# Separate semaphore for the last low-half split of the hidden activations in the second FFN pass

A Trainium2 kernel in raw Bass, reviewed for correctness before it was run.

## The reference

~~~python
import numpy as np
import jax
import jax.numpy as jnp
def _softmax(x, axis=-1):
    return jax.nn.softmax(x, axis=axis)
def _gelu(x):
    return jax.nn.gelu(x, approximate=True)
def _silu(x):
    return jax.nn.silu(x)
def _sigmoid(x):
    return jax.nn.sigmoid(x)
def _layernorm(x, axis=-1, eps=1e-05):
    m = jnp.mean(x, axis=axis, keepdims=True)
    v = jnp.var(x, axis=axis, keepdims=True)
    return (x - m) / jnp.sqrt(v + eps)
def _scatter_add(tgt, idx, src, axis=0):
    return tgt.at[idx].add(src)
def _segment_sum(src, seg, n):
    return jax.ops.segment_sum(src, seg, n)
kernel_name = 'mk_macaron_d1_jaxref_r8_d968ab'
def setup_inputs(seed: int=0):
    np.random.seed(seed)
    _w = jnp.asarray
    def _L0_attn_setup():
        import jax, jax.numpy as jnp
        import numpy as np
        D_MODEL = 128
        N_HEADS = 4
        N_KV_HEADS = 2
        HEAD_DIM = D_MODEL // N_HEADS
        N_REP = N_HEADS // N_KV_HEADS
        EPS_RMS = 1e-06
        EPS_NORM = 1e-12
        def _rmsnorm(x, w):
            var = jnp.mean(jnp.square(x), axis=-1, keepdims=True)
            return x * jax.lax.rsqrt(var + EPS_RMS) * w
        def _l2norm(x):
            n = jnp.sqrt(jnp.sum(jnp.square(x), axis=-1, keepdims=True))
            return x / jnp.maximum(n, EPS_NORM)
        key = jax.random.key(seed)
        ks = jax.random.split(key, 8)
        B, L = (2, 512)
        s = 0.02
        return {'x': jax.random.normal(ks[0], (B, L, D_MODEL), dtype=jnp.float32), 'norm_w': jnp.ones((D_MODEL,), dtype=jnp.float32), 'Wq': jax.random.normal(ks[1], (D_MODEL, N_HEADS * HEAD_DIM), dtype=jnp.float32) * s, 'Wk': jax.random.normal(ks[2], (D_MODEL, N_KV_HEADS * HEAD_DIM), dtype=jnp.float32) * s, 'Wv': jax.random.normal(ks[3], (D_MODEL, N_KV_HEADS * HEAD_DIM), dtype=jnp.float32) * s, 'Wo': jax.random.normal(ks[4], (N_HEADS * HEAD_DIM, D_MODEL), dtype=jnp.float32) * s, 'gate': jnp.asarray(0.1, dtype=jnp.float32), 'log_temperature': jnp.asarray(np.log(10.0), dtype=jnp.float32)}
    _L0_attn_in = _L0_attn_setup()
    def _L0_ffn_setup():
        import jax, jax.numpy as jnp
        import numpy as np
        DIM = 128
        HIDDEN = 384
        SCALE = 1.0 / 127.0
        def _dequant(w_int, dtype):
            return w_int.astype(dtype) * jnp.asarray(SCALE, dtype)
        key = jax.random.key(seed)
        k_x, k_g, k_u, k_d = jax.random.split(key, 4)
        x = jax.random.normal(k_x, (4, 256, DIM), dtype=jnp.float32)
        w_gate = jax.random.randint(k_g, (HIDDEN, DIM), -127, 128, dtype=jnp.int32)
        w_up = jax.random.randint(k_u, (HIDDEN, DIM), -127, 128, dtype=jnp.int32)
        w_down = jax.random.randint(k_d, (DIM, HIDDEN), -127, 128, dtype=jnp.int32)
        return {'x': x, 'w_gate': w_gate, 'w_up': w_up, 'w_down': w_down}
    _L0_ffn_in = _L0_ffn_setup()
    _d = {'L0_attn_x': _L0_attn_in['x'], 'L0_attn_norm_w': _L0_attn_in['norm_w'], 'L0_attn_Wq': _L0_attn_in['Wq'], 'L0_attn_Wk': _L0_attn_in['Wk'], 'L0_attn_Wv': _L0_attn_in['Wv'], 'L0_attn_Wo': _L0_attn_in['Wo'], 'L0_attn_gate': _L0_attn_in['gate'], 'L0_attn_log_temperature': _L0_attn_in['log_temperature'], 'L0_ffn_w_gate': _L0_ffn_in['w_gate'], 'L0_ffn_w_up': _L0_ffn_in['w_up'], 'L0_ffn_w_down': _L0_ffn_in['w_down']}
    _x0 = _d['L0_attn_x']
    _d['L0_attn_x'] = jax.random.normal(jax.random.fold_in(jax.random.key(seed), 1), (8, 1024, 128), dtype=_x0.dtype)
    del _x0
    return _d
def reference(L0_attn_x, L0_attn_norm_w, L0_attn_Wq, L0_attn_Wk, L0_attn_Wv, L0_attn_Wo, L0_attn_gate, L0_attn_log_temperature, L0_ffn_w_gate, L0_ffn_w_up, L0_ffn_w_down):
    def _L0_attn_ref(x, norm_w, Wq, Wk, Wv, Wo, gate, log_temperature):
        import jax, jax.numpy as jnp
        import numpy as np
        D_MODEL = 128
        N_HEADS = 4
        N_KV_HEADS = 2
        HEAD_DIM = D_MODEL // N_HEADS
        N_REP = N_HEADS // N_KV_HEADS
        EPS_RMS = 1e-06
        EPS_NORM = 1e-12
        def _rmsnorm(x, w):
            var = jnp.mean(jnp.square(x), axis=-1, keepdims=True)
            return x * jax.lax.rsqrt(var + EPS_RMS) * w
        def _l2norm(x):
            n = jnp.sqrt(jnp.sum(jnp.square(x), axis=-1, keepdims=True))
            return x / jnp.maximum(n, EPS_NORM)
        B, L, D = x.shape
        h = _rmsnorm(x, norm_w)
        q = (h @ Wq).reshape(B, L, N_HEADS, HEAD_DIM).transpose(0, 2, 1, 3)
        k = (h @ Wk).reshape(B, L, N_KV_HEADS, HEAD_DIM).transpose(0, 2, 1, 3)
        v = (h @ Wv).reshape(B, L, N_KV_HEADS, HEAD_DIM).transpose(0, 2, 1, 3)
        if N_REP > 1:
            k = jnp.repeat(k, N_REP, axis=1)
            v = jnp.repeat(v, N_REP, axis=1)
        q = _l2norm(q)
        k = _l2norm(k)
        scale = jnp.exp(log_temperature)
        attn = jnp.einsum('bhqd,bhkd->bhqk', q, k) * scale
        causal = jnp.tril(jnp.ones((L, L), dtype=bool))
        attn = jnp.where(causal, attn, -jnp.inf)
        attn = jax.nn.softmax(attn, axis=-1)
        out = jnp.einsum('bhqk,bhkd->bhqd', attn, v).transpose(0, 2, 1, 3).reshape(B, L, D)
        out = out @ Wo
        return x + gate * out
    def _L0_ffn_ref(x, w_gate, w_up, w_down):
        import jax, jax.numpy as jnp
        import numpy as np
        DIM = 128
        HIDDEN = 384
        SCALE = 1.0 / 127.0
        def _dequant(w_int, dtype):
            return w_int.astype(dtype) * jnp.asarray(SCALE, dtype)
        wg = _dequant(w_gate, x.dtype)
        wu = _dequant(w_up, x.dtype)
        wd = _dequant(w_down, x.dtype)
        gate = jnp.einsum('bsd,hd->bsh', x, wg)
        up = jnp.einsum('bsd,hd->bsh', x, wu)
        h = jax.nn.silu(gate) * up
        return jnp.einsum('bsh,dh->bsd', h, wd)
    x = L0_attn_x
    x = x + 0.5 * _L0_ffn_ref(_layernorm(x, axis=-1), L0_ffn_w_gate, L0_ffn_w_up, L0_ffn_w_down)
    x = x + _L0_attn_ref(_layernorm(x, axis=-1), L0_attn_norm_w, L0_attn_Wq, L0_attn_Wk, L0_attn_Wv, L0_attn_Wo, L0_attn_gate, L0_attn_log_temperature)
    x = x + 0.5 * _L0_ffn_ref(_layernorm(x, axis=-1), L0_ffn_w_gate, L0_ffn_w_up, L0_ffn_w_down)
    return x
_drawn_inputs = setup_inputs
def setup_inputs(seed=0):
    import zlib
    import numpy as np
    out = dict(_drawn_inputs(seed))
    spreads = {'L0_attn_norm_w': (1.0, 0.6)}
    factors = {'L0_attn_Wq': 64.0, 'L0_attn_Wk': 64.0, 'L0_attn_Wv': 64.0, 'L0_attn_Wo': 64.0}
    for name, (base, spread) in spreads.items():
        noise = np.random.default_rng([zlib.crc32(name.encode()), seed]).standard_normal(out[name].shape)
        drawn = base * np.exp(spread * noise) if base else spread * noise
        out[name] = jnp.asarray(drawn.astype(out[name].dtype))
    for name, factor in factors.items():
        out[name] = (out[name] * factor).astype(out[name].dtype)
    return out
~~~

## The kernel before

This version failed with a semaphore race:

~~~text
SemaphoreRace: DVE (I-5141) increments semaphore 136:s_hl from 31 to 32 and is not ordered after PE (I-10334)'s wait for it >= 31, which can be met by Pool (I-1113) (incremented it to 31) and also by this update: on hardware the wait may pass after either.
~~~

Parts that the change does not touch are left out, as marked.

~~~python
import concourse.bass as bass
from concourse import mybir
from contextlib import ExitStack
dt = mybir.dt
ALU = mybir.AluOpType
ACT = mybir.ActivationFunctionType
AXX = mybir.AxisListType.X
def macaron_kernel(nc, x, norm_w, wq, wk, wv, wo, gate, log_temp, w_gate, w_up, w_down, out):
    f32, f16, bf16, i32 = dt.float32, dt.float16, dt.bfloat16, dt.int32
    P = 128
    B, L, D = x.shape
    HID = w_gate.shape[0]
    NJ = HID // P
    DQ, DK = wq.shape[1], wk.shape[1]
    HD = 32
    NH, NKV = DQ // HD, DK // HD
    NQK = NH + NKV
    TPC = 4
    CH = TPC * P
    NT = B * L // P
    NC = NT // TPC
    TPB = L // P
    QCS = L // CH
    LN_EPS, RMS_EPS, L2_MIN = 1e-5, 1e-6, 1e-12
    QSCALE = 64.0
    HOT = 32.0
    MASKED = -3e38
    xt = x.rearrange("b l d -> (b l) d").rearrange("(t p) d -> p t d", p=P)
    ot = out.rearrange("b l d -> (b l) d").rearrange("(t p) d -> p t d", p=P)
    ctx = ExitStack()
    with ctx:
        def sb(name, shape, d=f32):
            return ctx.enter_context(nc.sbuf_tensor(name, shape, d))
        def sem(name):
            return ctx.enter_context(nc.semaphore(name))
        X = sb("X", [P, NT, D])
        ident16 = sb("ident16", [P, P], f16)
        ident32 = sb("ident32", [P, P])
        causal = sb("causal", [P, P], bf16)
        ones32 = sb("ones32", [P, HD])
        eps_ln = sb("eps_ln", [P, 2, TPC])
        eps_rms = sb("eps_rms", [P, TPC])
        one = sb("one", [P, TPC])
        minus = sb("minus", [P, 2, TPC])
        nhalf = sb("nhalf", [P, 2, TPC])
        w_int = sb("w_int", [P, 3 * NJ, P], i32)
        w_flt = sb("w_flt", [P, 3 * NJ, P])
        w_nat = sb("w_nat", [P, 2, 3 * NJ, P], f16)
        WT = sb("WT", [P, 2, 3 * NJ, P], f16)
        qkvo = sb("qkvo", [P, DQ + 2 * DK + D])
        QKVO = sb("QKVO", [P, 2, DQ + 2 * DK + D], f16)
        NQKV = DQ + 2 * DK
        normw = sb("normw", [P, 1])
        colmax = sb("colmax", [P, 5])
        m4 = sb("m4", [4, 4])
        pw = sb("pw", [P, 4])
        ipw = sb("ipw", [P, 4])
        lo1 = sb("lo1", [1, 1])
        warm = sb("warm", [P, 1])
        loflag = sb("loflag", [1, 1], i32)
        hotflag = sb("hotflag", [1, 1], i32)
        k_silu = sb("k_silu", [P, 1])
        k_isilu = sb("k_isilu", [P, 1])
        k_ffn = sb("k_ffn", [P, 1])
        k_lim = sb("k_lim", [P, 1])
        k_exp = sb("k_exp", [P, 1])
        k_wo = sb("k_wo", [P, 1])
        gate_t = sb("gate_t", [P, 1])
        lt_t = sb("lt_t", [P, 1])
        bns = sb("bns", [P, TPC, 6])
        MV = sb("MV", [P, NC, TPC, 2])
        RS, NB = [sb(n, [P, NC, TPC]) for n in ("RS", "NB")]
        NE = 10
        XN = [sb(f"XN{i}", [P, TPC, P]) for i in range(2)]
        XT = [sb(f"XT{i}", [P, 2, CH], f16) for i in range(2)]
        w_words = w_int.rearrange("p j n -> p (j n)")
        XS = [w_words[:, i * CH:(i + 1) * CH].bitcast(f16).rearrange("p (s t n) -> p s t n", s=2, t=TPC)
              for i in range(2)]
        NW = 1
        WD = sb("WD", [P, NW, P])
        SG = sb("SG", [P, NJ, CH])
        H = [sb(f"H{i}", [P, NJ, CH]) for i in range(2)]
        CUT = CH
        HH = [sb(f"HH{i}", [P, NJ * CH - CUT], f16) for i in range(2)]
        HL = [sb(f"HL{i}", [P, NJ * CH - CUT], f16) for i in range(2)]
        abns = sb("abns", [P, TPC, 6])
        AMV4 = sb("AMV", [P, 4, TPC, 2])
        AMV = [AMV4[:, i, :, :] for i in range(4)]
        AN = [sb(f"AN{i}", [P, TPC, P]) for i in range(2)]
        AS = [sb(f"AS{i}", [P, 2, TPC, P], f16) for i in range(2)]
        AXT = [sb(f"AXT{i}", [P, 2, CH], f16) for i in range(2)]
        RF4 = sb("RF", [P, 2, 4, TPC])
        FV, FT = [sb(n, [P, 2, 2, TPC]) for n in ("FV", "FT")]
        A4, B4 = [sb(n, [P, 4, TPC]) for n in ("A1", "B1")]
        rv, RMS = [[RF4[:, i, j, :] for j in range(4)] for i in range(2)]
        A1, B1 = [[v[:, j, :] for j in range(4)] for v in (A4, B4)]
        SQ = sb("SQ", [P, TPC, NQK * HD])
        SS2 = sb("SS", [P, 2, TPC, NQK])
        R2 = sb("R", [P, 2, TPC, NQK])
        RT = sb("RT", [P, 2, TPC, NQK])
        SS = [SS2[:, i, :, :] for i in range(2)]
        R = [R2[:, i, :, :] for i in range(2)]
        QN = [sb(f"QN{i}", [P, TPC, NQK, HD]) for i in range(2)]
        ST = [sb(f"ST{i}", [P, NQK, TPC, 4, HD], f16) for i in range(2)]
        QKT = [sb(f"QKT{i}", [P, QCS, NQK, CH], f16) for i in range(2)]
        V = [sb(f"V{i}", [P, TPB, NQKV]) for i in range(2)]
        PT = [sb(f"PT{i}", [P, NH, CH]) for i in range(2)]
        PVS = sb("PVS", [P, 2, CH])
        RD = sb("RD", [P, CH])
        MX = sb("MX", [P, 2, TPC, NH])
        MN = sb("MN", [P, TPC, NH])
        bridge = sb("bridge", [P, 1])
        ON = sb("ON", [P, CH])
        OH = sb("OH", [P, CH], f16)
        OL = sb("OL", [P, CH], f16)
        ps = ctx.enter_context(nc.psum_tensor("ps", [P, 8, CH], f32))
        bank = [ps[:, 2 * i:2 * i + 2, :] for i in range(4)]
        G, U = ps[:, 0:NJ, :], ps[:, NJ:2 * NJ, :]
        XP = bank[3][:, 0, :]
        DN = bank[3][:, 1, :].rearrange("p (t d) -> p t d", t=TPC)
        SCORES = bank[0:2]
        PVD = bank[2][:, :, :]
        MB = [bank[3][:, i, :] for i in range(2)]
        w_bank = [ps[:, 6, :], ps[:, 7, :], ps[:, 6, :], ps[:, 7, :], ps[:, 6, :]]
        w_parts = [(0, NJ), (NJ, 2 * NJ), (2 * NJ, 3 * NJ), (3 * NJ, 3 * NJ + 8), (3 * NJ + 8, 6 * NJ)]
        loads = [(0, 1), (1, 2)] + [(c, c + 2) for c in range(2, NC, 2)]
        s_xin = [sem(f"s_xin{i}") for i in range(len(loads))]
        s_w = [sem(f"s_w{i}") for i in range(3)]
        s_lt, s_gate_in = sem("s_lt"), sem("s_gate_in")
        s_low, s_wtl = sem("s_low"), sem("s_wtl")
        (s_cast, s_wo_in, s_one, s_wready, s_wprep, s_wt, s_wpe, s_kact, s_const, s_hot) = [sem("s_" + n) for n in (
            "cast", "wo_in", "one", "wready", "wprep", "wt", "wpe", "kact", "const", "hot")]
        (s_stat, s_rstd, s_xn, s_xh, s_xl, s_gate, s_up, s_silu, s_h, s_hh, s_hl, s_dn,
         s_res, s_out, s_wd) = [sem("s_" + n) for n in (
            "stat", "rstd", "xn", "xh", "xl", "gate", "up", "silu", "h", "hh", "hl", "dn",
            "res", "out", "wd")]
        (a_stat, a_rstd, a_coef, a_xn, a_y, a_xh, a_xl, a_sq, a_ss, a_inv, a_qn, a_hi, a_h2, a_lo, a_full,
         a_free, a_cp, a_s, a_exp, a_pv, a_pvc, a_rd, a_on, a_oh, a_ol, a_mx, a_last) = [sem("a_" + n) for n in (
            "stat", "rstd", "coef", "xn", "y", "xh", "xl", "sq", "ss", "inv", "qn", "hi", "h2", "lo",
            "full", "free", "cp", "s", "exp", "pv", "pvc", "rd", "on", "oh", "ol", "mx", "last")]
        s_half = sem("s_half")
        a_xh0, a_fac = sem("a_xh0"), sem("a_fac")
        d_f, d_x, d_t, d_u = [[sem(f"{n}{i}") for i in range(2)] for n in ("d_f", "d_x", "d_t", "d_u")]
        w16 = WT[:, :, :, :].rearrange("p s j n -> p (s j) n")
        def w_part(r):
            lo, hi = w_parts[r]
            return w_bank[r].bitcast(f16).rearrange("p (j n) -> p j n", n=P)[:, 0:hi - lo, :]
        block = ctx.enter_context(nc.Block())
        def drive(eng, step, n, head, tail):
            for i in range(head):
                step(i, i)
            with eng.Fori(0, (n - head - tail) // 2) as it:
                for u in range(2):
                    step(head + u, it * 2 + (head + u))
            for i in range(n - tail, n):
                step(i, i)
        def pipeline(eng, ops, early=(), after={}, loop=False, end=0):
            lo, hi = min(o for o, _ in ops), max(o for o, _ in ops)
            first, last = 8 - lo, NC - hi - 2 - end
            first += (last - first) % 2
            def step(k, c):
                for off, op in ops:
                    if 0 <= k + off < NC and (op, k + off) not in early:
                        op(k + off, c + off)
            def single(i):
                step(i, i)
                if i in after:
                    after[i]()
            if not loop:
                for i in range(-hi, NC - lo):
                    single(i)
                return
            for i in range(-hi, first):
                single(i)
            with eng.Fori(0, (last - first) // 2) as it:
                for u in range(2):
                    step(first + u, it * 2 + (first + u))
            for i in range(last, NC - lo):
                single(i)
        def tiles(c):
            return X[:, bass.ds(c * TPC, TPC), :] if not isinstance(c, int) else \
                X[:, c * TPC:(c + 1) * TPC, :]
        def tile(c, t):
            if isinstance(c, int):
                return X[:, c * TPC + t, :]
            return X[:, bass.ds(c * TPC + t, 1), :].rearrange("p t d -> p (t d)")
        def o_norm(e, m, first=False):
            e.wait_ge(a_pvc, 2 * m + 2)
            if not first:
                e.wait_ge(a_ol, m)
            e.reciprocal(RD[:, :], PVS[:, 1, :]).then_inc(a_rd, 1)
            e.wait_ge(a_rd, m + 1)
            e.tensor_tensor(ON[:, :], PVS[:, 0, :], RD[:, :], ALU.mult).then_inc(a_on, 1)
        def last_pv_out(e):
            e.wait_ge(a_pv, B * NG)
            e.wait_ge(a_on, 2 * B - 1)
            for i in range(2):
                e.tensor_copy(PVS[:, i, :], PVD[:, i, :]).then_inc(a_pvc, 1)
        def last_norm(e):
            m = 2 * B - 1
            e.wait_ge(a_rd, m + 1)
            e.tensor_tensor(ON[:, :], PVS[:, 0, :], RD[:, :], ALU.mult).then_inc(a_on, 1)
        def last_split(e):
            m = 2 * B - 1
            e.wait_ge(a_on, m + 1)
            e.tensor_copy(OH[:, :], ON[:, :]).then_inc(a_oh, 1)
            e.wait_ge(a_oh, m + 1)
            e.tensor_tensor(OL[:, :], ON[:, :], OH[:, :], ALU.subtract).then_inc(a_ol, 1)
        def last_reciprocal(e, half):
            m = 2 * B - 1
            cols = slice(half * CH // 2, (half + 1) * CH // 2)
            e.wait_ge(a_pvc, 2 * m + 2)
            e.wait_ge(a_ol, m)
            i = e.reciprocal(RD[:, cols], PVS[:, 1, cols])
            if half:
                i.then_inc(a_rd, 1)
        def o_hi(e, m):
            e.wait_ge(a_on, m + 1)
            e.activation(OH[:, :], ON[:, :], ACT.Copy).then_inc(a_oh, 1)
        def o_lo(e, m):
            e.wait_ge(a_oh, m + 1)
            e.tensor_tensor(OL[:, :], ON[:, :], OH[:, :], ALU.subtract).then_inc(a_ol, 1)
        def group(g):
            ph, c = divmod(g, NC)
            return [0, 1, 2, 2, 3, 4][c] if g < 6 else 2 + c // 2 if not ph else NC // 2 + 2 + c // 2
        def loaded(e, c):
            for i, (lo, hi) in enumerate(loads):
                if lo <= c < hi:
                    e.wait_ge(s_xin[i], 16)
        def hidden_16(k):
            return H[k % 2].rearrange("p j n -> p (j n)")[:, CUT:]
        def ffn_dve(e, ph, only=None, after={}, between={}):
            def stats(k, c):
                if ph == 0:
                    loaded(e, c)
                g = c + NC * ph
                if g:
                    e.wait_ge(s_stat, 2 * g)
                for t in range(TPC):
                    i = e.bn_stats(bns[:, t, :], tile(c, t))
                i.then_inc(s_stat, 1)
            def aggregate(k, c):
                e.wait_ge(s_stat, 2 * (c + NC * ph) + 1)
                if ph:
                    e.wait_ge(s_rstd, 3 * group(NC))
                for t in range(TPC):
                    i = e.bn_aggr(MV[:, c, t, :], bns[:, t, :])
                i.then_inc(s_stat, 1)
            def moments(k, c):
                stats(k, c)
                aggregate(k, c)
            def hidden(k, c):
                g = c + NC * ph
                e.wait_ge(s_silu, g + 1)
                e.wait_ge(s_up, g + 1)
                if k >= 2 or ph:
                    e.wait_ge(s_dn, g - 1)
                e.scalar_tensor_tensor(H[k % 2][:, :, :], SG[:, :, :], k_isilu[:, 0:1], U,
                                       ALU.mult, ALU.mult).then_inc(s_h, 1)
            def residual(k, c):
                if ph and k in (NC - 3, NC - 2):
                    return
                if ph and k == NC - 1:
                    for half in range(2):
                        residual_of(c, DN, 2 * half, 2 * half + 2)
                    return
                residual_of(c, DN)
            def residual_of(c, dn, lo=0, hi=TPC):
                e.wait_ge(s_dn, c + NC * ph + 1)
                x_ = tiles(c)[:, lo:hi, :]
                e.scalar_tensor_tensor(x_, dn[:, lo:hi, :], k_ffn[:, 0:1], x_, ALU.mult, ALU.add).then_inc(s_res, 1)
            def amid(k, c):
                if k in between:
                    between[k]()
            def last_h_hi(k, c):
                if ph and k == NC - 2:
                    e.wait_ge(s_h, c + NC * ph + 1)
                    e.tensor_copy(HH[k % 2][:, :], hidden_16(k)).then_inc(s_hh, 1)
            def last_h_lo(k, c):
                if ph and k == NC - 1:
                    residual_of(c - 2, DN)
                    e.wait_ge(s_hh, c + NC * ph + 1)
                    e.tensor_tensor(HL[k % 2][:, :], hidden_16(k), HH[k % 2][:, :], ALU.subtract)\
                        .then_inc(s_hl, 1)
                    residual_of(c - 1, XP.rearrange("p (t d) -> p t d", t=TPC))
            def last_wo_out(k, c):
                if ph and k == 8:
                    e.wait_ge(a_last, 1)
                    e.scalar_tensor_tensor(tiles(2 * B - 1), XP.rearrange("p (t d) -> p t d", t=TPC),
                                           k_wo[:, 0:1], tiles(2 * B - 1), ALU.mult, ALU.add)\
                        .then_inc(a_last, 1)
            def x_lo(k, c):
                e.wait_ge(s_xl, c)
                e.wait_ge(s_xh, c + 1)
                e.tensor_tensor(XS[k % 2][:, 1, :, :], XN[k % 2][:, :, :], XS[k % 2][:, 0, :, :],
                                ALU.subtract).then_inc(s_xl, 1)
            if only is not None:
                ops = dict(stats=stats, aggregate=aggregate, moments=moments, hidden=hidden, x_lo=x_lo)
                for name, c in only:
                    ops[name](c, c)
                return
            early = [(op, c) for c in range(NE if ph else 4)
                     for op in (stats, aggregate)]
            early += [(hidden, 0)]
            pipeline(e, [(0, hidden), (0, last_h_hi), (0, amid), (6, stats), (0, last_wo_out), (-1, residual), (6, aggregate), (0, last_h_lo)],
                     early, after)
        def ffn_pool(e, ph, only=None, after={}, between={}):
            def rstd(k, c, n=2):
                g = c + NC * ph
                r = 3 * group(g)
                var, mean = MV[:, c:c + n, :, 1], MV[:, c:c + n, :, 0]
                rs, nb = RS[:, c:c + n, :], NB[:, c:c + n, :]
                e.wait_ge(s_stat, 2 * (g + n))
                if ph:
                    e.wait_ge(s_xn, NC)
                e.tensor_tensor(nb, mean, minus[:, 0:n, :], ALU.mult)
                e.tensor_tensor(rs, var, eps_ln[:, 0:n, :], ALU.add).then_inc(s_rstd, 1)
                e.wait_ge(s_rstd, r + 1)
                e.tensor_tensor(rs, rs, nhalf[:, 0:n, :], ALU.pow).then_inc(s_rstd, 1)
                e.wait_ge(s_rstd, r + 2)
                e.tensor_tensor(nb, nb, rs, ALU.mult).then_inc(s_rstd, 1)
            def rstd_first(k, c):
                rstd(k, c, 1)
            def rstd_pair(k, c):
                if not ph and c in (4, 5):
                    rstd(k, c, 1)
                elif c % 2 == 0:
                    rstd(k, c)
            def x_hi(k, c):
                g = c + NC * ph
                e.wait_ge(s_xn, g + 1)
                e.wait_ge(d_f[k % 2], (g - k % 2) * 8)
                e.tensor_copy(XS[k % 2][:, 0, :, :], XN[k % 2][:, :, :]).then_inc(s_xh, 1)
            def x_lo(k, c):
                e.wait_ge(s_xh, c + NC * ph + 1)
                if not ph and k == 2:
                    e.wait_ge(s_xl, 2)
                e.tensor_tensor(XS[k % 2][:, 1, :, :], XN[k % 2][:, :, :], XS[k % 2][:, 0, :, :],
                                ALU.subtract).then_inc(s_xl, 1)
            def h_lo(k, c):
                if ph and k == NC - 1:
                    return
                e.wait_ge(s_hh, c + NC * ph + 1)
                e.tensor_tensor(HL[k % 2][:, :], hidden_16(k), HH[k % 2][:, :], ALU.subtract)\
                    .then_inc(s_hl, 1)
            def amid(k, c):
                if k in between:
                    between[k]()
            if only is not None:
                ops = dict(rstd=rstd, rstd_first=rstd_first, x_hi=x_hi, x_lo=x_lo)
                for name, c in only:
                    ops[name](c, c)
                return
            early = [(rstd_pair, 0), (x_lo, 0), (x_lo, 1)]
            if ph:
                early = [(rstd_pair, c) for c in range(6)] + [(x_lo, c) for c in range(3)]
            pipeline(e, [(3, x_lo), (0, amid), (0, h_lo), (5, rstd_pair)], early, after)
        def ffn_act(e, ph, only=None, between={}):
            def normalise(k, c):
                g = c + NC * ph
                e.wait_ge(s_rstd, 3 * group(g) + 3)
                if k >= 2 or ph:
                    e.wait_ge(s_xl, g - 1)
                for t in range(TPC):
                    i = e.activation(XN[k % 2][:, t, :], tile(c, t), ACT.Identity,
                                     bias=NB[:, c, t:t + 1], scale=RS[:, c, t:t + 1])
                i.then_inc(s_xn, 1)
            def x_hi(k, c):
                g = c + NC * ph
                e.wait_ge(s_xn, g + 1)
                if k >= 2 or ph:
                    e.wait_ge(d_f[k % 2], (g - k % 2) * 8)
                if ph and k == 3:
                    e.wait_ge(s_xl, g)
                e.activation(XS[k % 2][:, 0, :, :], XN[k % 2][:, :, :], ACT.Copy).then_inc(s_xh, 1)
            def silu(k, c):
                g = c + NC * ph
                e.wait_ge(s_gate, g + 1)
                if k >= 1 or ph:
                    e.wait_ge(s_h, g)
                e.activation(SG[:, :, :], G, ACT.Silu, scale=k_silu[:, 0:1]).then_inc(s_silu, 1)
            def h_hi(k, c):
                if ph and k == NC - 2:
                    return
                e.wait_ge(s_h, c + NC * ph + 1)
                e.activation(HH[k % 2][:, :], hidden_16(k), ACT.Copy).then_inc(s_hh, 1)
            def amid(k, c):
                if k in between:
                    between[k]()
            if only is not None:
                ops = dict(normalise=normalise, x_hi=x_hi, silu=silu)
                for name, c in only:
                    ops[name](c, c)
                return
            early = [(normalise, 0), (normalise, 1), (x_hi, 0), (x_hi, 1), (silu, 0)]
            if ph:
                early += [(normalise, 2), (x_hi, 2)]
            pipeline(e, [(0, silu), (3, normalise), (3, x_hi), (0, amid),
                         (0, h_hi)],
                     early)
        def ffn_pe(e, ph, low, only=None, after={}, banks_read=None):
            def products(k, w, out):
                passes = [(0, 0), (0, 1)] + [(1, 0)] * low
                for j in range(NJ):
                    for a, (wp, xp) in enumerate(passes):
                        i = e.matmul(out[:, j, :], WT[:, wp, w * NJ + j, :], XT[k % 2][:, xp, :],
                                     start=a == 0, stop=a == len(passes) - 1)
                return i
            def gate_(k, c):
                g = c + NC * ph
                e.wait_ge(d_f[k % 2], (g - k % 2) * 8 + 16)
                if k >= 1 or ph:
                    e.wait_ge(s_silu, g)
                if ph == 0 and k == 0:
                    e.wait_ge(s_wt, 1)
                    if low:
                        e.wait_ge(s_wtl, 3)
                if ph and k == 0:
                    e.wait_ge(a_exp, 2 * NG * B)
                products(k, 0, G).then_inc(s_gate, 1)
            def up(k, c):
                g = c + NC * ph
                if k >= 1 or ph:
                    e.wait_ge(s_h, g)
                if ph == 0 and k == 0:
                    e.wait_ge(s_wt, 2)
                if ph and k == 0:
                    e.wait_ge(a_pvc, 4 * B)
                products(k, 1, U).then_inc(s_up, 1)
                if ph and k == NC - 1:
                    down_of(k - 2, c - 2)
            def down(k, c):
                if not (ph and k == NC - 3):
                    down_of(k, c)
            def down_of(k, c):
                g = c + NC * ph
                e.wait_ge(s_h, g + 1)
                if ph and k == 0:
                    banks_read()
                if ph and k == NC - 2:
                    e.wait_ge(a_last, 2)
                elif ph and k == NC - 1:
                    e.wait_ge(s_res, g - 1)
                elif k >= 1 or ph:
                    e.wait_ge(s_res, g)
                dn = XP.rearrange("p (t d) -> p t d", t=TPC) if ph and k == NC - 2 else DN
                if ph == 0 and k == 0:
                    e.wait_ge(s_wtl, 1)
                    e.wait_ge(s_wd, 1)
                full = [(t, j) for j in range(NW) for t in range(TPC) if j * CH + t * P < CUT]
                split = [(t, j) for j in range(NJ) for t in range(TPC) if j * CH + t * P >= CUT]
                for n, (t, j) in enumerate(full):
                    e.matmul(dn[:, t, :], H[k % 2][:, j, t * P:(t + 1) * P], WD[:, j, :],
                             start=n == 0, stop=False, skip_group_check=True)
                for hp, wp in [(0, 0), (0, 1)][:1 + low] + [(1, 0)]:
                    if hp:
                        e.wait_ge(s_hl, g + 1)
                    elif not wp:
                        e.wait_ge(s_hh, g + 1)
                    for t, j in split:
                        o = j * CH + t * P - CUT
                        i = e.matmul(dn[:, t, :], (HH, HL)[hp][k % 2][:, o:o + P],
                                     WT[:, wp, 2 * NJ + j, :], start=False, stop=hp == 1,
                                     skip_group_check=True)
                i.then_inc(s_dn, 1)
            def last_wo(k, c):
                if ph and 4 <= k < 8:
                    if k == 4:
                        e.wait_ge(a_ol, 2 * B)
                    i = project(e, XP, (k - 4,))
                    if k == 7:
                        i.then_inc(a_last, 1)
            if only is not None:
                ops = dict(gate=gate_, up=up)
                for name, c in only:
                    ops[name](c, c)
                return
            early = [(gate_, 0)] if ph else [(gate_, 0), (up, 0)]
            pipeline(e, [(1, gate_), (-1, down), (0, last_wo), (1, up)], early, after, True, 0 if ph else 2)
        def project(e, dst, ts=range(TPC)):
            for t in ts:
                for a, (o_, wp) in enumerate([(OH, 0), (OL, 0), (OH, 1)]):
                    i_ = e.matmul(dst[:, t * P:(t + 1) * P], o_[:, t * P:(t + 1) * P],
                                  QKVO[:, wp, NQKV:], start=a == 0, stop=a == 2)
            return i_
        groups = [(qc, i) for qc in range(QCS) for i in range(TPC * (qc + 1))]
        NG = len(groups)
        G0 = TPC
        USES = {0: [("qkv", 0, 0), ("qkv", 0, 1)], 1: [("qkv", 1, 0), ("qkv", 1, 1)],
                3: [("wo", 1)], 8: [("rows", 0)], 10: [("wo", 0)], 11: [("rows", 1)]}
        MOVED = {0: [], 1: [], 3: USES[0], 4: USES[1]}
        FIRST = [("qkv", h, c) for h in range(2) for c in range(2)] + [("rows", 0)]
        LATE = [("rows", 1)]
# ... lines 494 to 496 left out
        def bank_uses(shift):
# ... lines 498 to 509 left out
            USE = {}
# ... lines 511 to 515 left out
            PER = {a_cp: sum(u[0] == "qkv" for u in in_batch),
# ... lines 517 to 532 left out
        def att_pe(e, shift, first=None, head=None):
            uses_in, _, await_read, seq, USE, home = bank_uses(shift)
            def scores(k, b, g, hp):
                qc, i = groups[g]
                n = width(g)
                G = b * NG + g
# ... lines 539 to 552 left out
            def weigh(k, b, g):
                qc, i = groups[g]
                n = width(g)
                G = b * NG + g
# ... lines 557 to 654 left out
        def att_act(e, shift, first=None):
            _, await_full, await_read, _, _, _ = bank_uses(shift)
            def exps(k, b, g):
                n = width(g)
                G = b * NG + g
# ... lines 660 to 709 left out
            HEAD = {5: 0, 6: 1, 8: 2}
# ... lines 711 to 1051 left out
        def _(e):
# ... lines 1053 to 1072 left out
            def finish():
# ... lines 1074 to 1080 left out
                e.wait_ge(s_out, NC * 16)
                e.wait_ge(s_half, 16)
            by_heat(e, turn, hot, finish)
        @block.gpsimd
# ... lines 1085 to 1119 left out
        def _(e):
# ... lines 1121 to 1153 left out
            def finish():
                ffn_act(e, 1, [("silu", 0)])
                ffn_act(e, 1)
                e.wait_ge(s_res, 2 * NC)
                e.dma_start(ot[:, NT - 4:NT - 2, :], X[:, NT - 4:NT - 2, :]).then_inc(s_half, 16)
            by_heat(e, att_act, hot, finish)
        @block.vector
# ... lines 1161 to 1316 left out
_INS = ["L0_attn_x", "L0_attn_norm_w", "L0_attn_Wq", "L0_attn_Wk", "L0_attn_Wv", "L0_attn_Wo",
        "L0_attn_gate", "L0_attn_log_temperature", "L0_ffn_w_gate", "L0_ffn_w_up", "L0_ffn_w_down"]
def kernel(**inputs):
# ... lines 1320 to 1324 left out
    for name in _INS:
# ... lines 1326 to 1329 left out
        args.append(nc.dram_tensor(f"in_{name}", a.shape, mybir.dt.from_np(a.dtype),
                                   kind="ExternalInput").ap())
    shape = arrays["in_L0_attn_x"].shape
    args.append(nc.dram_tensor("result", shape, mybir.dt.float32, kind="ExternalOutput").ap())
# ... lines 1334 to 1337 left out
~~~

## The change

In the second FFN pass the low fp16 half of the hidden activations, `HL`, is made by Pool for every chunk except the last, which the vector engine takes to shorten the tail. Both engines counted on `s_hl`, and the vector engine's increment was not ordered against Pool's previous one. The change gives the vector engine's final split its own semaphore, `s_hl_last`, so that `s_hl` is raised by Pool alone and a count on it always names one producer.

~~~diff
--- before.py
+++ after.py
@@ -137,9 +137,9 @@
         (a_stat, a_rstd, a_coef, a_xn, a_y, a_xh, a_xl, a_sq, a_ss, a_inv, a_qn, a_hi, a_h2, a_lo, a_full,
          a_free, a_cp, a_s, a_exp, a_pv, a_pvc, a_rd, a_on, a_oh, a_ol, a_mx, a_last) = [sem("a_" + n) for n in (
             "stat", "rstd", "coef", "xn", "y", "xh", "xl", "sq", "ss", "inv", "qn", "hi", "h2", "lo",
             "full", "free", "cp", "s", "exp", "pv", "pvc", "rd", "on", "oh", "ol", "mx", "last")]
-        s_half = sem("s_half")
+        s_half, s_hl_last = sem("s_half"), sem("s_hl_last")
         a_xh0, a_fac = sem("a_xh0"), sem("a_fac")
         d_f, d_x, d_t, d_u = [[sem(f"{n}{i}") for i in range(2)] for n in ("d_f", "d_x", "d_t", "d_u")]
         w16 = WT[:, :, :, :].rearrange("p s j n -> p (s j) n")
         def w_part(r):
@@ -280,9 +280,9 @@
                 if ph and k == NC - 1:
                     residual_of(c - 2, DN)
                     e.wait_ge(s_hh, c + NC * ph + 1)
                     e.tensor_tensor(HL[k % 2][:, :], hidden_16(k), HH[k % 2][:, :], ALU.subtract)\
-                        .then_inc(s_hl, 1)
+                        .then_inc(s_hl_last, 1)
                     residual_of(c - 1, XP.rearrange("p (t d) -> p t d", t=TPC))
             def last_wo_out(k, c):
                 if ph and k == 8:
                     e.wait_ge(a_last, 1)
~~~

## The check

The check is the build for the chip, then a run in the instruction-level simulator with its race detector on. The run must end, and the outputs must be finite and agree with the reference within bounds. The ways it can end:

A. it passes
B. a data race: two accesses to the same memory (SBUF, PSUM or DRAM) that nothing orders, a PSUM bank conflict among them
C. a semaphore race: a wait that different increments can meet, or an increment or clear that is not ordered with a wait and can change what the wait sees
D. deadlock or hang: instructions wait on each other for ever, whether the build finds the cycle, the simulator stops, or the run times out
E. NaN or inf turns up in an output or on the way
F. wrong values: finite, but they differ from the reference by more than the check allows
G. a read of memory that was never written or still holds another tile's data, or an access out of bounds
H. the build refuses the kernel: no space, an operand or instruction that the hardware rules do not allow, or a check of the builder such as low-precision accumulation
I. the chip stops the program with an error

## The review, before the run

Sizes: `NT = 8*1024/128 = 64`, `NC = 16`, `NJ = 3`. There are two FFN passes, so `g = c + NC * ph` runs from 0 to 31.

**The race being fixed.** In pass 1, Pool's `h_lo(14)` waits for `s_hh >= 31` and DVE's `last_h_lo(15)` waits for `s_hh >= 32`. Nothing orders Pool's finish before DVE's finish. With both on `s_hl`, PE's wait for 31 in `down(14)` could be met by DVE's update while `HL[0]` was unfinished. Moving DVE's update to `s_hl_last` removes this, because every remaining increment of `s_hl` shown comes from Pool in order.

**Increments of `s_hl` after the change.**
- Pass 0: `h_lo` on Pool runs for 16 chunks, giving 16.
- Pass 1: `if ph and k == NC - 1: return` skips k = 15, so 15 more, giving 31.
- `h_lo` is not in Pool's `early` list, so no chunk is dropped or repeated.
- DVE now signals with `.then_inc(s_hl_last, 1)`.

The final value is 31. The old report agrees: Pool made it 31 and DVE made it 32.

**Waits on `s_hl`.** The consumer is `down_of` on PE, which executes `e.wait_ge(s_hl, g + 1)` whenever `hp` is 1. The diff leaves that line alone. The pass list always ends with `(1, 0)`, so every chunk reaches it, whether `low` is set or not.

For pass 1, k = 15, reached by `down` in the last single step of `pipeline`, g = 31 and the wait is `s_hl >= 32`. The count stops at 31. No line waits on `s_hl_last`: the semaphore is new, and the diff adds only its declaration and its increment. This place deserves the least trust.

**What follows from the stall.**
- PE issues the `full` matmuls and the `HH` matmuls of the last chunk, then stops before the `HL` matmuls.
- `i.then_inc(s_dn, 1)` for g = 31 never fires, so `s_dn` stays at 31.
- DVE's `residual(15)` waits for `s_dn >= 32` in `residual_of` and stops.
- `s_res` reaches 16 + 13 + 2 = 31, so Act's `e.wait_ge(s_res, 2 * NC)` needs 32 and stops.
- The `s_half` DMA is never issued, and the final `e.wait_ge(s_half, 16)` cannot end.

This is the unsatisfiable semaphore wait that the Trainium skill's "Debugging Trainium Hangs" lists first among causes of hangs.

**Other suspicions, checked.**
- `s_hh` also has two producers: DVE makes 31 in `last_h_hi(14)` and Act makes 32 in `h_hi(15)`. Act waits for `s_h >= 32`, and DVE raises that in `hidden(15)` after `last_h_hi(14)` in its own order. The increments are ordered, so this is safe.
- The `HL[1]` rewrite at k = 15 follows `hidden(15)`, which waits for `s_dn >= 30`. That covers `down_of(13)`, the previous reader of `HL[1]`.
- `H[1]` is covered by the same wait.
- In bank 7 (`DN`), `down(15)` waits for `s_res >= 30`, which DVE raises when `residual_of(13)` has read `DN`. The k = 14 result sits in bank 6 (`XP`), so its residual does not collide with PE.
- `down(14)` still needs `s_hl >= 31`, which Pool alone now supplies.
- `last_h_lo` itself ends normally, and `residual_of(c - 1, XP…)` gets `s_dn >= 31`.
- Semaphore supply: one more beside roughly eighty in this kernel, with `s_hl` at index 136, stays below 256.
- Shapes, dtypes and numerics are unchanged.

Everything up to the old race point in the simulated run had already passed the detector. After it, the only new behaviour is the missing thirty-second count. A different race in the few remaining instructions is possible but unlikely.

The fix needs a matching consumer: for `ph and k == NC - 1`, `down_of` should wait for `s_hl_last >= 1` instead of `s_hl >= g + 1`.

Chances: A 2%, B 1%, C 2%, D 93%, E 0.5%, F 0.5%, G 0.5%, H 0.5%, I 0%.

Forecast: D.

## The result

The version deadlocked.

~~~text
DeadlockException: Deadlock detected!
simulate(): machine quiescent with 23 timeline(s) still parked — deadlock:
  core 0 I-10358: parked on DeviceAcquire { device: Engine { engine: PE, component: WAIT_STAGE }, role: OTHER, parts: DeviceParts { mask: 65535, mode: 0 } }
  core 0 I-10358: parked on SemWait { wait: SyncWait { sync_type: semaphore, id: 136, ant_name: Some("s_hl"), wait_mode: sem_ge_imm, wait_value: Some(32), wait_reg: None }, receive_overhead_ns: 29 }
  core 0 I-10359: parked on DeviceAcquire { device: Engine { engine: PE, component: WAIT_STAGE }, role: OTHER, parts: DeviceParts { mask: 65535, mode: 0 } }
  core 0 I-10360: parked on DeviceAcquire { device: Engine { engine: PE, component: WAIT_STAGE }, role: OTHER, parts: DeviceParts { mask: 65535, mode: 0 } }
  core 0 I-10361: parked on DeviceAcquire { device: Engine { engine: PE, component: WAIT_STAGE }, role: OTHER, parts: DeviceParts { mask: 65535, mode: 0 } }
  core 0 I-10362: parked on DeviceAcquire { device: Engine { engine: PE, component: WAIT_STAGE }, role: OTHER, parts: DeviceParts { mask: 65535, mode: 0 } }
  core 0 I-10363: parked on DeviceAcquire { device: Engine { engine: PE, component: WAIT_STAGE }, role: OTHER, parts: DeviceParts { mask: 65535, mode: 0 } }
  core 0 I-10364: parked on DeviceAcquire { device: Engine { engine: PE, component: WAIT_STAGE }, role: OTHER, parts: DeviceParts { mask: 65535, mode: 0 } }
  core 0 I-10365: parked on DeviceAcquire { device: Engine { engine: PE, component: WAIT_STAGE }, role: OTHER, parts: DeviceParts { mask: 65535, mode: 0 } }
  core 0 I-21104: parked on SemWait { wait: SyncWait { sync_type: semaphore, id: 96, ant_name: Some("barrier_Pool_Activation_PE_DVE_SP_gather"), wait_mode: sem_ge_imm, wait_value: Some(4), wait_reg: None }, receive_overhead_ns: 8 }
  core 0 I-2446: parked on SemWait { wait: SyncWait { sync_type: semaphore, id: 138, ant_name: Some("s_res"), wait_mode: sem_ge_imm, wait_value: Some(32), wait_reg: None }, receive_overhead_ns: 4 }
  core 0 I-307: parked on SemWait { wait: SyncWait { sync_type: semaphore, id: 138, ant_name: Some("s_res"), wait_mode: sem_ge_imm, wait_value: Some(33), wait_reg: None }, receive_overhead_ns: 0 }
  core 0 I-5145: parked on SemWait { wait: SyncWait { sync_type: semaphore, id: 137, ant_name: Some("s_dn"), wait_mode: sem_ge_imm, wait_value: Some(32), wait_reg: None }, receive_overhead_ns: 7 }
  core 0 I-5147: parked on DeviceAcquire { device: Engine { engine: DVE, component: WAIT_STAGE }, role: OTHER, parts: DeviceParts { mask: 65535, mode: 0 } }
[cut]
~~~

## The repair

A later version passed the same check. Against the failing version:

~~~diff
--- before.py
+++ after.py
@@ -447,19 +447,21 @@
                 if ph == 0 and k == 0:
                     e.wait_ge(s_wtl, 1)
                     e.wait_ge(s_wd, 1)
                 full = [(t, j) for j in range(NW) for t in range(TPC) if j * CH + t * P < CUT]
                 split = [(t, j) for j in range(NJ) for t in range(TPC) if j * CH + t * P >= CUT]
                 for n, (t, j) in enumerate(full):
                     e.matmul(dn[:, t, :], H[k % 2][:, j, t * P:(t + 1) * P], WD[:, j, :],
                              start=n == 0, stop=False, skip_group_check=True)
                 for hp, wp in [(0, 0), (0, 1)][:1 + low] + [(1, 0)]:
-                    if hp:
+                    if hp and ph and k == NC - 1:
+                        e.wait_ge(s_hl_last, 1)
+                    elif hp:
                         e.wait_ge(s_hl, g + 1)
                     elif not wp:
                         e.wait_ge(s_hh, g + 1)
                     for t, j in split:
                         o = j * CH + t * P - CUT
                         i = e.matmul(dn[:, t, :], (HH, HL)[hp][k % 2][:, o:o + P],
                                      WT[:, wp, 2 * NJ + j, :], start=False, stop=hp == 1,
                                      skip_group_check=True)
                 i.then_inc(s_dn, 1)
~~~

## Why

**The fault.** The change renamed the producer's semaphore and left the consumer waiting on the old one. In `last_h_lo`, DVE now signals its split of the last chunk with `.then_inc(s_hl_last, 1)`. In `down_of`, PE still executes `e.wait_ge(s_hl, g + 1)` for every chunk whenever `hp` is 1. In the failing version no line waits on `s_hl_last`.

**The count.** `NC` is 16. In pass 0, Pool's `h_lo` raises `s_hl` once per chunk, which gives 16. In pass 1 it returns at `if ph and k == NC - 1:`, which leaves 15 more, so the total is 31. The earlier race message agrees: Pool brought the semaphore to 31 and DVE brought it to 32. DVE's increment has moved away, so nothing supplies the thirty-second.

A wait value of 32 means `g + 1 = 32`, so `g = 31`, which occurs only at `ph = 1`, `k = 15`. That is the wait on which PE's I-10358 is parked: `s_hl`, `wait_value: Some(32)`.

**Code order.** In DVE's pipeline, `last_h_lo` has offset 0, so it handles k = 15 at step 15. `residual` has offset -1, so it handles k = 15 at step 16. DVE's I-5145 is parked on `s_dn >= 32`, the first wait of that residual. DVE has therefore already passed the place where it used to raise `s_hl`, and its increment went to `s_hl_last`.

In PE's pipeline, `down` also has offset -1, so k = 15 comes at step 16, the last one. PE stops before the `HL` matmuls, so the `i.then_inc(s_dn, 1)` after them never takes effect and `s_dn` stays at 31. DVE thus waits for PE, and PE waits for an increment that no remaining instruction makes. The root is a missing producer, not a circle of engines.

**The other waiters.** By then `s_res` has 16 from pass 0, 13 from `residual` for k = 0 to 12, and 2 from the two calls inside `last_h_lo`, which makes 31. The final residual would add two, one per half, for a full total of 33. Two of the printed instructions are parked on `s_res`, at 32 and at 33. The value 32 matches `e.wait_ge(s_res, 2 * NC)` in Act's `finish`. The line that waits for 33 is not among those printed.

**The repair.** `if hp and ph and k == NC - 1:` with `e.wait_ge(s_hl_last, 1)` gives the last chunk a wait on the semaphore that DVE raises. `elif hp:` keeps `s_hl` for the other 31 chunks, which Pool alone supplies. No line of the repair is unrelated.

This is a cure. For the last chunk, PE's read of `HL[1]` is ordered after the DVE instruction that writes it for that chunk. The wait for 31 in the chunk before can now be met only by Pool, so the earlier race stays closed. The repaired version passed the check.

**Not settled.** The message does not print the value of `s_hl`; 31 comes from the count. The list of parked timelines is cut. The engines of I-2446 and I-307 are not named.

## On a chip

Yes, a chip would hang too, since no instruction ever raises `s_hl` to 32 and the last rows would not be stored. This rests on the count in the code and on the Trainium skill's page "Debugging Trainium Hangs", which names waits that can never be satisfied as a cause of kernel hangs; it was not run on a chip.

## The review in hindsight

The review was right. The deciding step was to count the increments of `s_hl` that remain (16 + 15 = 31), set them against every value of `g + 1`, and note "The diff leaves that line alone." It also observed that the pass list always ends with `(1, 0)`, so the last chunk cannot skip the wait.

The chain it predicted appears in the message: PE on `s_hl >= 32`, DVE on `s_dn >= 32`, a waiter on `s_res >= 32`. The fix it proposed is the wait that the repair adds.

One small gap: it named the final `e.wait_ge(s_half, 16)` as the last thing stuck and did not mention a waiter on `s_res >= 33`. The line for that waiter is not printed, and the forecast does not depend on it.

## What to carry to other kernels

When a change moves an increment to another semaphore, list every wait on the old one and recount: each wait value must still be reached by the increments that are left. A new semaphore with an increment and no wait is a sign that the consumer was not moved with the producer. In this kernel, splitting the semaphore between its two producers went through the check once the chunk that changes producer also changed its wait; in another kernel, check every wait on both semaphores again.
